# Mixer prologue: layer-norm statistics, reciprocal deviation and first skip product split into two halves of four sequences

A Trainium2 kernel in raw Bass, reviewed for correctness before it was run.

## The reference

~~~python
import numpy as np
import jax
import jax.numpy as jnp
def _softmax(x, axis=-1):
    return jax.nn.softmax(x, axis=axis)
def _gelu(x):
    return jax.nn.gelu(x, approximate=True)
def _silu(x):
    return jax.nn.silu(x)
def _sigmoid(x):
    return jax.nn.sigmoid(x)
def _layernorm(x, axis=-1, eps=1e-05):
    m = jnp.mean(x, axis=axis, keepdims=True)
    v = jnp.var(x, axis=axis, keepdims=True)
    return (x - m) / jnp.sqrt(v + eps)
def _scatter_add(tgt, idx, src, axis=0):
    return tgt.at[idx].add(src)
def _segment_sum(src, seg, n):
    return jax.ops.segment_sum(src, seg, n)
kernel_name = 'mk_flamingo_gated_d2_seqx_r8_1856b7'
def setup_inputs(seed: int=0):
    np.random.seed(seed)
    _w = jnp.asarray
    def _rec_inputs():
        import jax
        import jax.numpy as jnp
        _rk = jax.random.key(seed)
        x = -0.0002928 + 1 * jax.random.normal(jax.random.fold_in(_rk, 1), (8, 128, 256), jnp.float32)
        _lenS = 128 - jax.random.randint(jax.random.fold_in(_rk, 7), (8,), 0, max(1, 128 // 4) + 1, jnp.int32)
        _lenS2 = 128 - jax.random.randint(jax.random.fold_in(_rk, 8), (8,), 0, max(1, 128 // 4) + 1, jnp.int32)
        fside_S2_0 = -0.00337071 + 1.01897 * jax.random.normal(jax.random.fold_in(_rk, 11), (128,), jnp.float32)
        _ctx_2048P = jax.random.normal(jax.random.fold_in(_rk, 12), (8, 16, 256), jnp.float32)
        _ctx_2048c = jax.random.dirichlet(jax.random.fold_in(_rk, 512), 0.3 * jnp.ones((16,), jnp.float32), (8, 128))
        _ctx_2048t = jnp.einsum('bsk,bkd->bsd', _ctx_2048c, _ctx_2048P)
        _ctx_2048t = _ctx_2048t * jax.lax.rsqrt(jnp.mean(jnp.square(_ctx_2048t)) + 1e-12) * 0.953939
        ctx_2048 = 0.000675642 + 1.00031 * (_ctx_2048t + 0.3 * jax.random.normal(jax.random.fold_in(_rk, 612), (8, 128, 256), jnp.float32))
        _validS = jnp.arange(128)[None, :] < _lenS[:, None]
        _validS2 = jnp.arange(128)[None, :] < _lenS2[:, None]
        _causal = jnp.tril(jnp.ones((128, 128), dtype=bool))
        mask_Bx1xSxS_fk0 = jnp.where(jnp.broadcast_to(_validS[:, None, None, :], (8, 1, 128, 128)), -1000000000.0, 0.0).astype(jnp.float32)
        _g = jax.random.normal(jax.random.fold_in(_rk, 9001), (2, 2), jnp.float32)
        _g = jnp.sign(_g) * jnp.maximum(jnp.abs(_g), 1.0) + (_g == 0) * 1.0
        g_xattn = _g[0]
        g_ffn = _g[1]
        return (x, fside_S2_0, ctx_2048, mask_Bx1xSxS_fk0, g_xattn, g_ffn)
    x, fside_S2_0, ctx_2048, mask_Bx1xSxS_fk0, g_xattn, g_ffn = _rec_inputs()
    def _L0_xattn_setup():
        import jax, jax.numpy as jnp
        import numpy as np
        key = jax.random.key(seed)
        ks = jax.random.split(key, 5)
        B, D, L, NH = (2, 128, 256, 8)
        H = D // NH
        return {'v': jax.random.normal(ks[0], (B, D, L), jnp.float32), 'k': jax.random.normal(ks[1], (H, L), jnp.float32) * 0.1, 'bias': jax.random.normal(ks[2], (D,), jnp.float32), 'x1': jax.random.normal(ks[3], (B, D, L), jnp.float32), 'x2': jax.random.normal(ks[4], (B, D, L), jnp.float32), 'num_heads': NH}
    _L0_xattn_all = _L0_xattn_setup()
    _L0_xattn_in = {k: v for k, v in _L0_xattn_all.items() if k in ('k',)}
    del _L0_xattn_all
    def _L0_ffn_setup():
        import jax, jax.numpy as jnp
        import numpy as np
        HIDDEN = 256
        NUM_EXPERTS = 8
        TOP_K = 2
        MOE_INTER = 176
        SHARED_INTER = 704
        def _silu_and_mul(gu):
            i = gu.shape[-1] // 2
            return jax.nn.silu(gu[:, :i]) * gu[:, i:]
        key = jax.random.key(seed)
        ks = jax.random.split(key, 7)
        s = 0.02
        return {'hidden_states': jax.random.normal(ks[0], (2, 256, HIDDEN), dtype=jnp.float32), 'gate_w': jax.random.normal(ks[1], (NUM_EXPERTS, HIDDEN), dtype=jnp.float32) * s, 'shared_gate_w': jax.random.normal(ks[2], (1, HIDDEN), dtype=jnp.float32) * s, 'shared_gate_up_w': jax.random.normal(ks[3], (2 * SHARED_INTER, HIDDEN), dtype=jnp.float32) * s, 'shared_down_w': jax.random.normal(ks[4], (HIDDEN, SHARED_INTER), dtype=jnp.float32) * s, 'w13': jax.random.normal(ks[5], (NUM_EXPERTS, 2 * MOE_INTER, HIDDEN), dtype=jnp.float32) * s, 'w2': jax.random.normal(ks[6], (NUM_EXPERTS, HIDDEN, MOE_INTER), dtype=jnp.float32) * s}
    _L0_ffn_all = _L0_ffn_setup()
    _L0_ffn_in = {k: v for k, v in _L0_ffn_all.items() if k in ('gate_w', 'shared_gate_w', 'shared_gate_up_w', 'shared_down_w', 'w13', 'w2')}
    del _L0_ffn_all
    def _L1_xattn_setup():
        import jax, jax.numpy as jnp
        import numpy as np
        import math
        B, S, HID, H = (2, 256, 256, 32)
        D = HID // H
        AL = 10
        def _rope_tables(seq_len, dim, dtype):
            inv_freq = 1.0 / 10000.0 ** (np.arange(0, dim, 2, dtype=np.float32) / dim)
            t = np.arange(seq_len, dtype=np.float32)
            freqs = np.outer(t, inv_freq)
            emb = np.concatenate([freqs, freqs], -1)
            return (jnp.asarray(np.cos(emb), dtype), jnp.asarray(np.sin(emb), dtype))
        def _rotate_half(x):
            x1, x2 = jnp.split(x, 2, axis=-1)
            return jnp.concatenate([-x2, x1], axis=-1)
        key = jax.random.key(seed)
        ks = jax.random.split(key, 8)
        hidden_states = jax.random.normal(ks[0], (B, S, HID), dtype=jnp.float32)
        adapter = jax.random.normal(ks[1], (B, AL, HID), dtype=jnp.float32)
        causal = jnp.tril(jnp.ones((S, S), dtype=bool))
        attention_mask = jnp.broadcast_to(jnp.where(causal, 0.0, -1000000000.0).astype(jnp.float32)[None, None], (B, 1, S, S))
        scale = 0.02
        Wq = jax.random.normal(ks[2], (HID, HID), dtype=jnp.float32) * scale
        Wk = jax.random.normal(ks[3], (HID, HID), dtype=jnp.float32) * scale
        Wv = jax.random.normal(ks[4], (HID, HID), dtype=jnp.float32) * scale
        Wo = jax.random.normal(ks[5], (HID, HID), dtype=jnp.float32) * scale
        gate = jax.random.normal(ks[6], (1, H, 1, 1), dtype=jnp.float32) * 0.1
        return {'hidden_states': hidden_states, 'attention_mask': attention_mask, 'adapter': adapter, 'Wq': Wq, 'Wk': Wk, 'Wv': Wv, 'Wo': Wo, 'gate': gate}
    _L1_xattn_all = _L1_xattn_setup()
    _L1_xattn_in = {k: v for k, v in _L1_xattn_all.items() if k in ('Wq', 'Wk', 'Wv', 'Wo', 'gate')}
    del _L1_xattn_all
    def _L1_ffn_setup():
        import jax, jax.numpy as jnp
        import numpy as np
        TOPK = 6
        CAP = 128
        ROUTE_SCALE = 1.0
        key = jax.random.key(seed)
        k = jax.random.split(key, 6)
        B, T, C = (2, 256, 256)
        E, H, HS = (64, 32, 64)
        std = 0.01
        return {'x': jax.random.normal(k[0], (B, T, C), jnp.float32), 'w_gate': jax.random.normal(k[1], (C, E), jnp.float32) * std, 'w_shared_up': jax.random.normal(k[2], (C, 2 * HS), jnp.float32) * std, 'w_shared_down': jax.random.normal(k[3], (HS, C), jnp.float32) * std, 'w_up': jax.random.normal(k[4], (E, C, 2 * H), jnp.float32) * std, 'w_down': jax.random.normal(k[5], (E, H, C), jnp.float32) * std}
    _L1_ffn_all = _L1_ffn_setup()
    _L1_ffn_in = {k: v for k, v in _L1_ffn_all.items() if k in ('w_gate', 'w_shared_up', 'w_shared_down', 'w_up', 'w_down')}
    del _L1_ffn_all
    return {'x': x, 'fside_S2_0': fside_S2_0, 'ctx_2048': ctx_2048, 'mask_Bx1xSxS_fk0': mask_Bx1xSxS_fk0, 'g_xattn': g_xattn, 'g_ffn': g_ffn, 'L0_xattn_k': _L0_xattn_in['k'], 'L0_ffn_gate_w': _L0_ffn_in['gate_w'], 'L0_ffn_shared_gate_w': _L0_ffn_in['shared_gate_w'], 'L0_ffn_shared_gate_up_w': _L0_ffn_in['shared_gate_up_w'], 'L0_ffn_shared_down_w': _L0_ffn_in['shared_down_w'], 'L0_ffn_w13': _L0_ffn_in['w13'], 'L0_ffn_w2': _L0_ffn_in['w2'], 'L1_xattn_Wq': _L1_xattn_in['Wq'], 'L1_xattn_Wk': _L1_xattn_in['Wk'], 'L1_xattn_Wv': _L1_xattn_in['Wv'], 'L1_xattn_Wo': _L1_xattn_in['Wo'], 'L1_xattn_gate': _L1_xattn_in['gate'], 'L1_ffn_w_gate': _L1_ffn_in['w_gate'], 'L1_ffn_w_shared_up': _L1_ffn_in['w_shared_up'], 'L1_ffn_w_shared_down': _L1_ffn_in['w_shared_down'], 'L1_ffn_w_up': _L1_ffn_in['w_up'], 'L1_ffn_w_down': _L1_ffn_in['w_down']}
def reference(x, fside_S2_0, ctx_2048, mask_Bx1xSxS_fk0, g_xattn, g_ffn, L0_xattn_k, L0_ffn_gate_w, L0_ffn_shared_gate_w, L0_ffn_shared_gate_up_w, L0_ffn_shared_down_w, L0_ffn_w13, L0_ffn_w2, L1_xattn_Wq, L1_xattn_Wk, L1_xattn_Wv, L1_xattn_Wo, L1_xattn_gate, L1_ffn_w_gate, L1_ffn_w_shared_up, L1_ffn_w_shared_down, L1_ffn_w_up, L1_ffn_w_down):
    import jax
    import jax.numpy as jnp
    def _L0_xattn_ref(v, k, bias, x1, x2, num_heads):
        import jax, jax.numpy as jnp
        import numpy as np
        B, D, L = v.shape
        H = D // num_heads
        fft_size = 2 * L
        vr = v.reshape(B, H, num_heads, L)
        x1r = x1.reshape(B, H, num_heads, L)
        x2r = x2.reshape(B, H, num_heads, L)
        kv = vr[:, :, :, None, :] * x2r[:, :, None, :, :]
        k_f = jnp.fft.rfft(k.astype(jnp.float32), n=fft_size)
        y = jnp.fft.irfft(jnp.fft.rfft(kv, n=fft_size) * k_f[None, :, None, None, :], n=fft_size)[..., :L]
        skip = bias.astype(jnp.float32).reshape(H, num_heads)[None, :, :, None, None]
        y = y + kv * skip
        out = jnp.einsum('bhijl,bhil->bhjl', y, x1r)
        return out.reshape(B, D, L)
    def _L0_ffn_ref(hidden_states, gate_w, shared_gate_w, shared_gate_up_w, shared_down_w, w13, w2):
        import jax, jax.numpy as jnp
        import numpy as np
        HIDDEN = 256
        NUM_EXPERTS = 8
        TOP_K = 2
        MOE_INTER = 176
        SHARED_INTER = 704
        def _silu_and_mul(gu):
            i = gu.shape[-1] // 2
            return jax.nn.silu(gu[:, :i]) * gu[:, i:]
        orig_shape = hidden_states.shape
        x = hidden_states.reshape(-1, orig_shape[-1])
        shared = _silu_and_mul(x @ shared_gate_up_w.T) @ shared_down_w.T
        shared = shared * jax.nn.sigmoid(x @ shared_gate_w.T)
        router_logits = x @ gate_w.T
        probs = jax.nn.softmax(router_logits.astype(jnp.float32), axis=-1)
        routing_weights, selected_experts = jax.lax.top_k(probs, TOP_K)
        combined = jnp.zeros(x.shape, dtype=jnp.float32)
        E = w13.shape[0]
        for e in range(E):
            w_e = jnp.where(selected_experts == e, routing_weights, 0.0).sum(-1)
            h = _silu_and_mul(x @ w13[e].T) @ w2[e].T
            combined = combined + w_e[:, None] * h.astype(jnp.float32)
        out = shared + combined.astype(x.dtype)
        return out.reshape(orig_shape)
    def _L1_xattn_ref(hidden_states, attention_mask, adapter, Wq, Wk, Wv, Wo, gate):
        import jax, jax.numpy as jnp
        import numpy as np
        import math
        B, S, HID, H = (2, 256, 256, 32)
        D = HID // H
        AL = 10
        def _rope_tables(seq_len, dim, dtype):
            inv_freq = 1.0 / 10000.0 ** (np.arange(0, dim, 2, dtype=np.float32) / dim)
            t = np.arange(seq_len, dtype=np.float32)
            freqs = np.outer(t, inv_freq)
            emb = np.concatenate([freqs, freqs], -1)
            return (jnp.asarray(np.cos(emb), dtype), jnp.asarray(np.sin(emb), dtype))
        def _rotate_half(x):
            x1, x2 = jnp.split(x, 2, axis=-1)
            return jnp.concatenate([-x2, x1], axis=-1)
        bsz, q_len, hid = hidden_states.shape
        n_heads = gate.shape[1]
        head_dim = hid // n_heads
        inv_sqrt_d = 1.0 / math.sqrt(head_dim)
        def split_heads(x, length):
            return x.reshape(bsz, length, n_heads, head_dim).transpose(0, 2, 1, 3)
        q = split_heads(hidden_states @ Wq, q_len)
        k = split_heads(hidden_states @ Wk, q_len)
        v = split_heads(hidden_states @ Wv, q_len)
        cos, sin = _rope_tables(q_len, head_dim, q.dtype)
        q = q * cos + _rotate_half(q) * sin
        k = k * cos + _rotate_half(k) * sin
        scores = jnp.einsum('bhqd,bhkd->bhqk', q, k) * inv_sqrt_d
        scores = scores + attention_mask
        scores = jnp.maximum(scores, jnp.finfo(scores.dtype).min)
        w = jax.nn.softmax(scores.astype(jnp.float32), axis=-1).astype(q.dtype)
        attn_output = jnp.einsum('bhqk,bhkd->bhqd', w, v)
        adapter_len = adapter.shape[1]
        a_k = split_heads(adapter @ Wk, adapter_len)
        a_v = split_heads(adapter @ Wv, adapter_len)
        a_scores = jnp.einsum('bhqd,bhkd->bhqk', q, a_k) * inv_sqrt_d
        a_scores = jnp.tanh(gate) * jax.nn.softmax(a_scores.astype(jnp.float32), axis=-1).astype(q.dtype)
        attn_output = attn_output + jnp.einsum('bhqk,bhkd->bhqd', a_scores, a_v)
        attn_output = attn_output.transpose(0, 2, 1, 3).reshape(bsz, q_len, hid)
        return attn_output @ Wo
    def _L1_ffn_ref(x, w_gate, w_shared_up, w_shared_down, w_up, w_down):
        import jax, jax.numpy as jnp
        import numpy as np
        TOPK = 6
        CAP = 128
        ROUTE_SCALE = 1.0
        B, T, C = x.shape
        E = w_gate.shape[1]
        x_flat = x.reshape(-1, C)
        N = x_flat.shape[0]
        su = x_flat @ w_shared_up
        y_s, g_s = jnp.split(su, 2, axis=-1)
        shared = jax.nn.silu(g_s) * y_s @ w_shared_down
        scores = jax.nn.sigmoid(x_flat @ w_gate)
        _, topk_idx = jax.lax.top_k(scores, TOPK)
        w = jnp.take_along_axis(scores, topk_idx, axis=-1)
        w = w / w.sum(-1, keepdims=True) * ROUTE_SCALE
        flat_e = topk_idx.reshape(-1)
        oh = jax.nn.one_hot(flat_e, E, dtype=jnp.int32)
        pos = jnp.take_along_axis(jnp.cumsum(oh, axis=0), flat_e[:, None], axis=1)[:, 0] - 1
        valid = pos < CAP
        pos_c = jnp.where(valid, pos, CAP - 1)
        token_ids = jnp.repeat(jnp.arange(N), TOPK)
        x_disp = jnp.zeros((E, CAP, C), x.dtype).at[flat_e, pos].set(x_flat[token_ids], mode='drop')
        up = jnp.einsum('ecd,edh->ech', x_disp, w_up)
        g_r, v_r = jnp.split(up, 2, axis=-1)
        h_r = jax.nn.silu(g_r) * v_r
        out_r = jnp.einsum('ech,ehd->ecd', h_r, w_down)
        y_ts = out_r[flat_e, pos_c]
        y_ts = jnp.where(valid[:, None], y_ts, 0.0)
        routed = (y_ts.reshape(N, TOPK, C) * w[:, :, None]).sum(axis=1)
        return (shared + routed).reshape(B, T, C)
    x = x + jnp.tanh(g_xattn[0]) * _L0_xattn_ref(_layernorm(x, axis=-1), L0_xattn_k, fside_S2_0, ctx_2048, ctx_2048, 8)
    x = x + jnp.tanh(g_ffn[0]) * _L0_ffn_ref(_layernorm(x, axis=-1), L0_ffn_gate_w, L0_ffn_shared_gate_w, L0_ffn_shared_gate_up_w, L0_ffn_shared_down_w, L0_ffn_w13, L0_ffn_w2)
    x = x + jnp.tanh(g_xattn[1]) * _L1_xattn_ref(_layernorm(x, axis=-1), mask_Bx1xSxS_fk0, ctx_2048, L1_xattn_Wq, L1_xattn_Wk, L1_xattn_Wv, L1_xattn_Wo, L1_xattn_gate)
    x = x + jnp.tanh(g_ffn[1]) * _L1_ffn_ref(_layernorm(x, axis=-1), L1_ffn_w_gate, L1_ffn_w_shared_up, L1_ffn_w_shared_down, L1_ffn_w_up, L1_ffn_w_down)
    return x
_drawn_inputs = setup_inputs
def setup_inputs(seed=0):
    import zlib
    import numpy as np
    out = dict(_drawn_inputs(seed))
    spreads = {'g_ffn': (-1.0, 0.6)}
    factors = {'L0_ffn_gate_w': 8.0,
     'L0_ffn_shared_gate_w': 8.0,
     'L0_ffn_shared_gate_up_w': 8.0,
     'L0_ffn_shared_down_w': 8.0,
     'L0_ffn_w13': 8.0,
     'L0_ffn_w2': 8.0,
     'L1_xattn_Wq': 8.0,
     'L1_xattn_Wk': 8.0,
     'L1_xattn_Wv': 4.247,
     'L1_xattn_Wo': 4.242,
     'L1_xattn_gate': 8.0,
     'L1_ffn_w_gate': 29.182,
     'L1_ffn_w_shared_up': 8.0,
     'L1_ffn_w_shared_down': 8.0,
     'L1_ffn_w_up': 27.696,
     'L1_ffn_w_down': 27.831}
    for name, (base, spread) in spreads.items():
        noise = np.random.default_rng([zlib.crc32(name.encode()), seed]).standard_normal(out[name].shape)
        drawn = base * np.exp(spread * noise) if base else spread * noise
        out[name] = jnp.asarray(drawn.astype(out[name].dtype))
    for name, factor in factors.items():
        out[name] = (out[name] * factor).astype(out[name].dtype)
    return out
~~~

## The kernel before

This version passed the check below.

Parts that the change does not touch are left out, as marked.

~~~python
from contextlib import ExitStack
import numpy as np
import concourse.bass as bass
from concourse import mybir
ALU = mybir.AluOpType
ACT = mybir.ActivationFunctionType
AX_X = mybir.AxisListType.X
F32 = mybir.dt.float32
F32R = mybir.dt.float32r
BF16 = mybir.dt.bfloat16
P = 128
FIRST = 0
SETUP = 7
NSEQ = 8
TOK = 128
C = 256
KC = C // P
EPS = 1e-5
GROUPS = 16
GI = TOK // GROUPS
HIDDEN = 2112
UPW = 2 * HIDDEN
KT = -(-HIDDEN // P)
KLAST = HIDDEN - (KT - 1) * P
TGROUPS = [(g, min(4, KT - g)) for g in range(0, KT, 4)]
NTG = len(TGROUPS)
# ... lines 27 to 31 left out
WCOLS = KC * UPW + KT * C + KC * ROUTE1
DOWN_AT = KC * UPW
ROUTE_AT = DOWN_AT + KT * C
WCHUNK = WCOLS // 16
HEADS = 32
HD = C // HEADS
QUADS = HEADS // 4
ATTNW = 4 * C
LOWEST = -(2.0 - 2.0 ** -10) * 2.0 ** 127
class Steps:
    def __init__(self, eng, sem, base):
        self.eng, self.sem, self.base, self.n = eng, sem, base, 0
    def mark(self, ins):
        ins.then_inc(self.sem, 1)
        self.n += 1
    def wait(self):
        self.eng.wait_ge(self.sem, self.base + self.n)
def settled(eng, passed):
# ... lines 50 to 54 left out
def program(nc, x, ctx_t, toep, bias, gates, head_gate, mask_q, mask_k, w_ffn0, w_attn, w_ffn1,
            ident_d, before_d, rope_d, out):
    with ExitStack() as ctx:
        def sem(name):
            return ctx.enter_context(nc.semaphore(name))
        def sb_in(scope):
            return lambda name, shape, dt=F32: scope.enter_context(nc.sbuf_tensor(name, shape, dt))
        sb = sb_in(ctx)
        ps = ctx.enter_context(nc.psum_tensor("ps", [P, 8, 512], F32))
        X = sb("residual", [P, NSEQ, C])
        CTXT = sb("ctx_t", [P, KC, NSEQ, TOK])
# ... lines 66 to 70 left out
        G = sb("gates", [P, 4])
        TG = sb("tanh_gates", [P, 4])
        HG = sb("head_gate", [P, HEADS])
        THG = sb("tanh_head_gate", [P, HEADS])
# ... lines 75 to 78 left out
        raw = sb("raw_weights", [P, 2, WCHUNK])
        mhalf = sb("minus_half", [P, NSEQ])
        stats = sb("stats", [P, NSEQ, 6])
        mv = sb("mean_var", [P, NSEQ, 2])
        veps = sb("var_eps", [P, NSEQ])
        rstd = sb("rstd", [P, NSEQ])
        with ExitStack() as scope:
            sa = sb_in(scope)
            xn_u = sa("xn_then_skip", [P, NSEQ * C])
            XN = xn_u[:].rearrange("p (b c) -> p b c", b=NSEQ)
            U = xn_u[:].rearrange("p (k b s) -> p k b s", k=KC, b=NSEQ)
            VT = sa("v_t", [P, KC, NSEQ, TOK])
            R = sa("mixed_t", [P, KC, NSEQ, TOK])
            T = sa("toeplitz", [P, 2, C])
            KV = sa("kv", [P, 2, KC, 512])
            Z = sa("z", [P, 2, KC, 512])
            SK = sa("skip_sum", [P, KC * NSEQ * GROUPS])
            bias_b = sa("bias_b", [P, TOK])
            before_f = sa("before_f", [P, P])
        with ExitStack() as scope:
# ... lines 99 to 103 left out
            SG = sf("silu_gate", [P, 4, 256])
            HID = sf("hidden", [P, HIDDEN])
# ... lines 106 to 108 left out
            sel8 = sf("select8", [P, 8])
            neg_max = sf("neg_max", [P, 1])
            ex = sf("exps", [P, E1 + 2])
            ex_sum = sf("exp_sum", [P, 1])
            prob = sf("prob", [P, E1 + 8])
            marked = sf("marked", [P, E1 + 8])
            W = sf("route_w", [P, E1])
            WV = sf("route_w_valid", [P, E1])
            tmp1 = sf("tmp1", [P, E1])
            chosen = sf("chosen", [P, E1], BF16)
            earlier = sf("earlier", [P, E1], BF16)
        with ExitStack() as scope:
            sc = sb_in(scope)
            xa_hi = sc("xa_hi", [P, KC, TOK], F32R)
            xa_lo = sc("xa_lo", [P, KC, TOK], F32R)
            ca_hi = sc("ctx_then_out_t_hi", [P, KC, TOK], F32R)
            ca_lo = sc("ctx_then_out_t_lo", [P, KC, TOK], F32R)
            ot_hi, ot_lo = ca_hi, ca_lo
            T1 = sc("xn_then_rope", [P, 2, HEADS, HD])
            xn_a = T1[:, 0].rearrange("p h d -> p (h d)")
            T2 = sc("rope_sin_then_out", [P, 2, HEADS, HD])
            KAT = sc("ka_t", [P, 2, QUADS, 2, TOK], F32R)
            QT = sc("q_t", [P, 2, QUADS, TOK], F32R)
            VS = sc("v_staged", [P, 2, HEADS, HD])
            MX = sc("row_max", [P, 4, 2, 2, QUADS // 2])
            MXS = sc("max_split", [P, 4, 2, 2, QUADS])
            MXT = sc("max_t", [P, TOK], F32R)
            mask_q_sb = sc("mask_q", [P, 2, TOK])
            mask_raw = sc("mask_raw", [P, 2, TOK])
            mask_hi = sc("mask_hi", [P, 2, TOK], F32R)
            mask_lo = sc("mask_lo", [P, 2, TOK], F32R)
            PR = sc("probs", [P, 4, 4, TOK])
            den = sc("den", [P, 2, HEADS])
            QS = sc("q_stack", [P, HEADS, 32])
            KS = sc("k_stack", [P, HEADS, 32])
            AS = sc("a_stack", [P, HEADS, 32])
            QB = sc("q_blocks", [P, QUADS, 4, TOK], F32R)
            V9 = sc("v_ones", [P, 2, 2, HEADS, HD + 1])
        in_x = [sem("in_x0"), sem("in_x1")]
        in_ctx, in_const, in_late = sem("in_ctx"), sem("in_const"), sem("in_late")
        in_toep = [sem("in_toep0"), sem("in_toep1")]
        in_raw = [sem("in_raw0"), sem("in_raw1")]
        chunk_hi, chunk_lo, later_lo = sem("chunk_hi"), sem("chunk_lo"), sem("later_lo")
        consts = sem("consts")
        passed = sem("passed")
        gates_ready = sem("gates_ready")
        out_stored = sem("out_stored")
        a_steps, a_var, a_rstd, a_xn = sem("a_steps"), sem("a_var"), sem("a_rstd"), sem("a_xn")
        a_xt, a_vt = sem("a_xt"), sem("a_vt")
        a_kv, a_y, a_zread, a_red = sem("a_kv"), sem("a_y"), sem("a_zread"), sem("a_red")
        a_skip, a_u, a_rt, a_res = sem("a_skip"), sem("a_u"), sem("a_rt"), sem("a_res")
        a_rsum = sem("a_rsum")
        def split_hi(act, slot, landed, dst, width):
            act.wait_ge(in_raw[slot], 16 * landed)
            act.copy(dst, raw[:, slot, 0:width]).then_inc(chunk_hi, 1)
        def split_lo(eng, slot, n1, dst, hi, width, done):
            eng.wait_ge(chunk_hi, n1)
            eng.tensor_tensor(dst, raw[:, slot, 0:width], hi.bitcast(F32), ALU.subtract).then_inc(done, 1)
        def mixer_sync(sp):
            sp.dma_start(X[:, 0:4, :], x[0:4].rearrange("b s c -> s b c")).then_inc(in_x[0], 16)
            sp.dma_start(X[:, 4:8, :], x[4:8].rearrange("b s c -> s b c")).then_inc(in_x[1], 16)
            sp.dma_start(ident[:], ident_d).then_inc(in_const, 16)
            sp.dma_start(CTXT[:], ctx_t.rearrange("p (k b s) -> p k b s", k=KC, b=NSEQ)).then_inc(in_ctx, 16)
            sp.dma_start(bias_b[:], bias.partition_broadcast(P)).then_inc(in_const, 16)
            sp.dma_start(G[:], gates.partition_broadcast(P)).then_inc(in_const, 16)
            sp.dma_start(HG[:], head_gate.partition_broadcast(P)).then_inc(in_const, 16)
            sp.dma_start(rope[:], rope_d.rearrange("p (a b d) -> p a b d", a=2, b=2)).then_inc(in_const, 16)
            sp.dma_start(before_f[:], before_d).then_inc(in_const, 16)
            with sp.Fori(0, GROUPS // 2) as i:
                for par in range(2):
                    h = 2 * i + par
                    sp.wait_ge(a_y, h + 1)
                    sp.dma_start(T[:, par, :], toep[h]).then_inc(in_toep[par], 16)
                    sp.wait_ge(chunk_lo, h + 1)
                    sp.dma_start(raw[:, par, 0:WCHUNK], w_ffn0[h]).then_inc(in_raw[par], 16)
            sp.wait_ge(a_res, 4)
            sp.dma_start(wa_raw[:], w_attn.rearrange("p (k n) -> p k n", k=KC)).then_inc(in_late, 16)
        def mixer_scalar(act):
            act.wait_ge(in_const, 16 * 6)
            act.activation(TG[:], G[:], ACT.Tanh).then_inc(gates_ready, 1)
            act.activation(THG[:], HG[:], ACT.Tanh).then_inc(gates_ready, 1)
            for n in range(4):
                act.wait_ge(a_xt, n + 1)
                act.copy(VT[:, :, 2 * n:2 * n + 2, :],
                         ps[:, n, :].rearrange("p (k b s) -> p k b s", k=KC, b=2)).then_inc(a_vt, 1)
            with act.Fori(0, GROUPS // 2) as i:
                for par in range(2):
                    h = 2 * i + par
                    split_hi(act, par, i + 1, w_hi[:, bass.ds(h * WCHUNK, WCHUNK)], WCHUNK)
        def mixer_gpsimd(pool):
            pool.wait_ge(a_var, 1)
            pool.tensor_tensor(rstd[:], veps[:], mhalf[:], ALU.pow).then_inc(a_rstd, 1)
            pool.wait_ge(a_vt, 4)
            pool.wait_ge(in_ctx, 16)
            with pool.Fori(0, GROUPS // 2) as i:
                for par in range(2):
                    h = 2 * i + par
                    pool.wait_ge(a_y, h + 1)
                    for mb in range(KC):
                        v = VT[:, mb, :, bass.ds(h * GI, GI)].unsqueeze(3).to_broadcast([P, NSEQ, GI, GI])
                        k = CTXT[:, mb, :, bass.ds(h * GI, GI)].unsqueeze(2).to_broadcast([P, NSEQ, GI, GI])
                        pool.tensor_tensor(
                            KV[:, par, mb, :].rearrange("p (b i j) -> p b i j", b=NSEQ, i=GI), v, k, ALU.mult,
                        ).then_inc(a_kv, 1)
            pool.wait_ge(a_skip, 1)
            pool.tensor_tensor(
                U[:].rearrange("p k b (h j) -> p (k b h) j", j=GI),
                CTXT[:].rearrange("p k b (h j) -> p (k b h) j", j=GI),
                SK[:].unsqueeze(2).to_broadcast([P, KC * NSEQ * GROUPS, GI]), ALU.mult).then_inc(a_u, 1)
        def mixer_tensor(pe):
            pe.sem_inc(a_y, 2)
            pe.sem_inc(a_zread, 2)
            pe.wait_ge(in_const, 16 * 6)
            for n in range(4):
                pe.wait_ge(a_xn, 2 * n + 2)
                for kb in range(KC):
                    for b2 in range(2):
                        at = (kb * 2 + b2) * TOK
                        mm = pe.transpose(ps[:, n, at:at + TOK], XN[:, 2 * n + b2, kb * P:(kb + 1) * P], ident[:])
                mm.then_inc(a_xt, 1)
            with pe.Fori(0, GROUPS // 2) as i:
                for par in range(2):
                    h = 2 * i + par
                    y0, y1 = ps[:, 4 + 2 * par, :], ps[:, 5 + 2 * par, :]
                    pe.wait_ge(in_toep[par], 16 * i + 16)
                    pe.wait_ge(a_kv, 2 * h + 2)
                    pe.wait_ge(a_zread, h + 1)
                    pe.matmul(y0, T[:, par, 0:P], KV[:, par, 0, :], start=True, stop=True)
                    pe.matmul(y1, T[:, par, P:C], KV[:, par, 0, :], start=True, stop=False)
                    pe.matmul(y1, T[:, par, 0:P], KV[:, par, 1, :], start=False, stop=True).then_inc(a_y, 1)
            for n in range(4):
                pe.wait_ge(a_rsum, n + 1)
                for b2 in range(2):
                    for lb in range(KC):
                        at = b2 * C + lb * P
                        mm = pe.transpose(ps[:, n, at:at + P], R[:, lb, 2 * n + b2, :], ident[:])
                mm.then_inc(a_rt, 1)
        def mixer_vector(dve):
            st = Steps(dve, a_steps, 0)
            dve.sem_inc(chunk_lo, 2)
            dve.memset(mhalf[:], -0.5).then_inc(consts, 1)
            dve.memset(ones_bf[:], 1.0).then_inc(consts, 1)
            for b in range(NSEQ):
                dve.wait_ge(in_x[b // 4], 16)
                st.mark(dve.bn_stats(stats[:, b, :], X[:, b, :]))
            for b in range(NSEQ):
                dve.wait_ge(a_steps, b + 1)
                st.mark(dve.bn_aggr(mv[:, b, :], stats[:, b, :]))
            st.wait()
            dve.tensor_scalar(veps[:], mv[:, :, 1], EPS, None, ALU.add).then_inc(a_var, 1)
            dve.wait_ge(a_rstd, 1)
            for b in range(NSEQ):
                dve.tensor_scalar(XN[:, b, :], X[:, b, :], mv[:, b, 0:1], rstd[:, b:b + 1],
                                  ALU.subtract, ALU.mult).then_inc(a_xn, 1)
            dve.wait_ge(in_const, 16 * 6)
            dve.tensor_copy(ident_r[:], ident[:]).then_inc(consts, 1)
            dve.tensor_copy(before[:], before_f[:]).then_inc(consts, 1)
            dve.wait_ge(a_vt, 4)
            dve.wait_ge(in_ctx, 16)
            st.mark(dve.tensor_tensor(U[:], VT[:], CTXT[:], ALU.mult))
            st.wait()
            flat = "p k b s -> p (k b) s"
            st.mark(dve.tensor_tensor(U[:].rearrange(flat), U[:].rearrange(flat),
                                      bias_b[:].unsqueeze(1).to_broadcast([P, KC * NSEQ, TOK]), ALU.mult))
            st.wait()
            dve.tensor_reduce(SK[:], U[:].rearrange("p k b (h j) -> p (k b h) j", j=GI), AX_X, ALU.add
                              ).then_inc(a_skip, 1)
            with dve.Fori(0, GROUPS // 2) as i:
                for par in range(2):
                    h = 2 * i + par
                    dve.wait_ge(a_y, 2 + h + 1)
                    for lb in range(KC):
                        x1 = CTXT[:, lb, :, bass.ds(h * GI, GI)].unsqueeze(3).to_broadcast([P, NSEQ, GI, GI])
                        four = "p (b i j) -> p b i j"
                        ins = dve.tensor_tensor(
                            Z[:, par, lb, :].rearrange(four, b=NSEQ, i=GI),
                            ps[:, 4 + 2 * par + lb, :].rearrange(four, b=NSEQ, i=GI), x1, ALU.mult)
                    ins.then_inc(a_zread, 1)
                    split_lo(dve, par, h + 1, w_lo[:, bass.ds(h * WCHUNK, WCHUNK)],
                             w_hi[:, bass.ds(h * WCHUNK, WCHUNK)], WCHUNK, chunk_lo)
                    dve.wait_ge(a_zread, 2 + h + 1)
                    for lb in range(KC):
                        dve.tensor_reduce(R[:, lb, :, bass.ds(h * GI, GI)],
                                          Z[:, par, lb, :].rearrange("p (b i j) -> p b j i", b=NSEQ, i=GI),
                                          AX_X, ALU.add).then_inc(a_red, 1)
            dve.wait_ge(a_u, 1)
            dve.wait_ge(a_red, 2 * GROUPS)
            for n in range(4):
                two = slice(2 * n, 2 * n + 2)
                dve.tensor_tensor(R[:, :, two, :], R[:, :, two, :], U[:, :, two, :], ALU.add).then_inc(a_rsum, 1)
            dve.wait_ge(gates_ready, 2)
            for n in range(4):
                dve.wait_ge(a_rt, n + 1)
                xs = X[:, 2 * n:2 * n + 2, :].rearrange("p b c -> p (b c)")
                dve.scalar_tensor_tensor(xs, ps[:, n, :], TG[:, 0:1], xs, ALU.mult, ALU.add).then_inc(a_res, 1)
        class Norm:
            STEPS = 2
            def __init__(self, tag, xn):
                self.steps, self.var, self.rstd, self.xn_ready = (
                    sem(f"{tag}_norm_steps"), sem(f"{tag}_var"), sem(f"{tag}_rstd"), sem(f"{tag}_xn"))
                self.xn = xn
            def stats(self, dve, b):
                dve.bn_stats(stats[:, 0, :], X[:, b, :]).then_inc(self.steps, 1)
            def aggregate(self, dve, b):
                dve.wait_ge(self.steps, self.STEPS * b + 1)
                settled(dve, passed)
                dve.bn_aggr(mv[:, 0, :], stats[:, 0, :]).then_inc(self.steps, 1)
            def variance(self, dve, b):
                dve.wait_ge(self.steps, self.STEPS * b + 2)
                dve.tensor_scalar(veps[:, 0:1], mv[:, 0, 1:2], EPS, None, ALU.add).then_inc(self.var, 1)
            def scale(self, dve, b):
                dve.wait_ge(self.rstd, b + 1)
                dve.tensor_scalar(self.xn, X[:, b, :], mv[:, 0, 0:1], rstd[:, 0:1],
                                  ALU.subtract, ALU.mult).then_inc(self.xn_ready, 1)
            def vector(self, dve, b, xn_free):
                self.stats(dve, b)
                self.aggregate(dve, b)
                self.variance(dve, b)
                xn_free()
                self.scale(dve, b)
            def gpsimd(self, pool, b):
                pool.wait_ge(self.var, b + 1)
                pool.tensor_tensor(rstd[:, 0:1], veps[:, 0:1], mhalf[:, 0:1], ALU.pow).then_inc(self.rstd, 1)
        class Ffn:
            def __init__(self, layer):
                tag = f"f{layer}"
                self.layer = layer
                self.norm = Norm(tag, xn_f[:])
                self.xt, self.xh, self.xl = sem(f"{tag}_xt"), sem(f"{tag}_xh"), sem(f"{tag}_xl")
                self.logit, self.neg, self.exps = sem(f"{tag}_logit"), sem(f"{tag}_neg"), sem(f"{tag}_exps")
                self.w_ready, self.chosen, self.pos = sem(f"{tag}_w_ready"), sem(f"{tag}_chosen"), sem(f"{tag}_pos")
                self.valid, self.up, self.used = sem(f"{tag}_valid"), sem(f"{tag}_up"), sem(f"{tag}_used")
                self.silu, self.weighted, self.ht = sem(f"{tag}_silu"), sem(f"{tag}_weighted"), sem(f"{tag}_ht")
                self.hh, self.hl, self.down = sem(f"{tag}_hh"), sem(f"{tag}_hl"), sem(f"{tag}_down")
                self.res, self.rsteps, self.pread = sem(f"{tag}_res"), sem(f"{tag}_rsteps"), sem(f"{tag}_pread")
                if layer == 0:
                    self.units = [(2 * I0 * n, 2 * I0, I0 * n, I0) for n in range(12)]
                    self.need = [3, 6, 9, 12, 12]
                    self.order = ["u0", "u1", "u2", "u3", "u4", "T0", "u5", "u6", "u7", "T1", "u8", "D0", "u9",
                                  "u10", "T2", "u11", "D1", "X", "T3", "D2", "T4", "R", "D3", "D4"]
                    self.tg = 1
                    self.nroute = ROUTE0
                else:
                    self.units = [(512 * n, 512, 256 * n, 256) for n in range(8)] + [(4096, 128, 2048, 64)]
                    self.need = [2, 4, 6, 8, 9]
                    self.order = ["u0", "u1", "P", "u2", "u3", "T0", "u4", "u5", "T1", "D0", "u6", "u7", "T2", "u8",
                                  "X", "D1", "T3", "D2", "T4", "R", "D3", "D4"]
                    self.tg = 3
                    self.nroute = ROUTE1
                self.nu = len(self.units)
# ... lines 359 to 392 left out
            RSTEPS = (7, 8)
            def r_vector(self, dve, b):
# ... lines 395 to 397 left out
                if self.layer == 0:
                    dve.wait_ge(self.logit, b + 1)
                    settled(dve, passed)
                    st.mark(dve.max(top8[:], ps[:, 7, C:C + E0]))
                    st.wait()
                    dve.tensor_scalar(neg_max[:], top8[:, 0:1], -1.0, None, ALU.mult).then_inc(self.neg, 1)
                    dve.wait_ge(self.exps, 2 * b + 2)
                    st.mark(dve.reciprocal(tmp1[:, 0:1], ex_sum[:]))
                    st.mark(dve.tensor_scalar(tmp1[:, 1:2], ex[:, E0:E0 + 1], 1.0, None, ALU.add))
                    st.wait()
                    st.mark(dve.tensor_scalar(prob[:, 0:n], ex[:, 0:n], tmp1[:, 0:1], None, ALU.mult))
                else:
                    dve.wait_ge(self.exps, b + 1)
                    st.mark(dve.tensor_scalar(tmp1[:], ex[:, 0:n], 1.0, None, ALU.add))
                    st.wait()
                    st.mark(dve.reciprocal(prob[:, 0:n], tmp1[:]))
                st.wait()
                settled(dve, passed)
                st.mark(dve.max(top8[:], prob[:, 0:n]))
                st.wait()
                st.mark(dve.tensor_copy(sel8[:, 0:top], top8[:, 0:top]))
                st.wait()
                settled(dve, passed)
                st.mark(dve.match_replace(marked[:, 0:width], sel8[:], prob[:, 0:width], -3.0))
                st.wait()
                if self.layer == 0:
                    dve.reciprocal(W[:, n:n + 1], tmp1[:, 1:2]).then_inc(self.pread, 1)
                    dve.scalar_tensor_tensor(W[:, 0:n], marked[:, 0:n], -2.0, prob[:, 0:n],
                                             ALU.is_lt, ALU.mult).then_inc(self.w_ready, 1)
                else:
                    st.mark(dve.scalar_tensor_tensor(W[:], marked[:, 0:n], -2.0, prob[:, 0:n],
                                                     ALU.is_lt, ALU.mult))
                    st.wait()
                    st.mark(dve.reduce_sum(ex_sum[:], W[:], axis=AX_X))
                    st.wait()
                    st.mark(dve.reciprocal(tmp1[:, 0:1], ex_sum[:]))
                    st.wait()
                    dve.tensor_scalar(W[:], W[:], tmp1[:, 0:1], None, ALU.mult).then_inc(self.w_ready, 1)
                    dve.tensor_scalar(chosen[:], marked[:, 0:n], -2.0, None, ALU.is_lt).then_inc(self.chosen, 1)
                assert st.n == self.RSTEPS[self.layer], st.n
            def p_tensor(self, pe, b):
# ... lines 439 to 443 left out
            def p_vector(self, dve, b):
# ... lines 445 to 447 left out
                dve.scalar_tensor_tensor(WV[:], ps[:, 7, 384:384 + E1], float(CAP), W[:],
                                         ALU.is_lt, ALU.mult).then_inc(self.valid, 1)
                dve.tensor_tensor(earlier[:], earlier[:], chosen[:], ALU.add).then_inc(self.pread, 1)
            def bank_turn(self, u):
                if u >= 4:
# ... lines 453 to 482 left out
            def u_vector(self, dve, b, u):
# ... lines 484 to 489 left out
                if self.layer == 0:
                    e = E0 if u < 4 else u - 4
                    dve.scalar_tensor_tensor(self.hid_of(u), self.silu_of(u), W[:, e:e + 1], self.parts(u)[1],
                                             ALU.mult, ALU.mult).then_inc(self.used, 1)
                else:
                    dve.tensor_tensor(self.hid_of(u), self.silu_of(u), self.parts(u)[1], ALU.mult
                                      ).then_inc(self.used, 1)
            def u_gpsimd(self, pool, b, u):
# ... lines 498 to 500 left out
                h = self.hid_of(u)
                pool.tensor_tensor(h, h, WV[:, 8 * u:8 * u + 8].unsqueeze(2).to_broadcast([P, 8, I1]), ALU.mult
                                   ).then_inc(self.weighted, 1)
            def ht_turn(self, g):
# ... lines 505 to 547 left out
            def res_vector(self, dve, b):
                dve.wait_ge(self.down, 1 + b + 1)
                dve.scalar_tensor_tensor(X[:, b, :], ps[:, 6, 0:C], TG[:, self.tg:self.tg + 1], X[:, b, :],
                                         ALU.mult, ALU.add).then_inc(self.res, 1)
            def tensor(self, pe):
                pe.sem_inc(self.used, self.nu)
# ... lines 554 to 579 left out
                body(NSEQ - 1, True)
            def scalar(self, act, beside=None):
                self.x_scalar(act, 0)
                self.r_scalar(act, 0)
# ... lines 584 to 599 left out
            def vector(self, dve):
# ... lines 601 to 605 left out
                dve.wait_ge(consts, 6 if self.layer == 0 else 8)
                self.norm.vector(dve, 0, lambda: None)
                self.x_vector(dve, 0)
                self.r_vector(dve, 0)
# ... lines 610 to 627 left out
                body(NSEQ - 1, True)
            def gpsimd(self, pool, beside=None):
                self.norm.gpsimd(pool, 0)
                if beside:
# ... lines 632 to 643 left out
        class Attention:
            FX, FQK, FV, FA, FQT0, FQT1, FKT0, FAT0, FKT1, FAT1 = range(10)
            TWO_MAXIMA = (6, 7, 9, 10)
# ... lines 647 to 681 left out
            def no_out_scalar(self, act, b):
                self.filled(act, self.half_out(b), 1)
                for s in self.mread:
                    act.sem_inc(s, 1)
            def fill_ready(self, pe, half, f):
                pe.wait_ge(self.mread[f % 2], 1 + half + f // 2)
                return ps[:, 6 + f % 2, :]
            def filled(self, eng, half, f):
                eng.wait_ge(self.mdone, 2 * half + f + 1)
                return ps[:, 6 + f % 2, :]
            def used_up(self, eng, half, f):
                eng.wait_ge(self.mread[f % 2], 1 + half + f // 2 + 1)
            @staticmethod
            def max_heads(k):
# ... lines 696 to 699 left out
            def query_blocks_sync(self, sp, b, par, part):
                quads = slice(4 * part, 4 * part + 4)
                if b is not FIRST:
                    sp.wait_ge(self.sk, 16 * (b - 1) + 8 * (part + 1))
# ... lines 704 to 767 left out
            def project_x_tensor(self, pe, b, f, lo, width):
                half = self.half_front(b)
                self.used_up(pe, half, self.FX)
                bank = self.fill_ready(pe, half, f)
                for kc in range(KC):
                    mm = split3(pe, bank[:, 0:width], xa_hi[:, kc, :], xa_lo[:, kc, :],
# ... lines 774 to 779 left out
            def turn_tensor(self, pe, b, fills):
                half = self.half_front(b)
                for f in fills:
                    if f in (self.FAT0, self.FAT1):
                        self.used_up(pe, half, self.FA)
                        stack, g0 = AS, 4 * (f == self.FAT1)
                    elif f in (self.FQT0, self.FQT1):
                        pe.wait_ge(self.qkl, 2 * b + 1)
                        stack, g0 = QS, 4 * (f == self.FQT1)
                    else:
                        pe.wait_ge(self.qkl, 2 * b + 2)
                        stack, g0 = KS, 4 * (f == self.FKT1)
                    bank = self.fill_ready(pe, half, f)
                    for q in range(4):
                        g = g0 + q
# ... lines 795 to 797 left out
            def sq_tensor(self, pe, b, par, k):
# ... lines 799 to 806 left out
                r, g0 = self.max_heads(k)
                rows = slice(32 * r, 32 * r + 32)
                pe.wait_ge(self.sqread, 16 * b + k + 1)
                for j in range(2):
# ... lines 811 to 926 left out
            def adapter_scalar(self, act, b):
                if b is not FIRST:
                    self.filled(act, self.half_front(b - 1), self.FA)
                if not isinstance(b, int) or b > 2:
                    self.filled(act, self.half_out(b - 3), 1)
                act.copy(ca_hi[:], CTXT[:, :, b, :]).then_inc(self.ch, 1)
            def mask_scalar(self, act, b, par):
                act.wait_ge(self.mask_kept, b + 1)
# ... lines 935 to 958 left out
            def turn_scalar(self, act, b, par, fills):
                for f in fills:
                    bank = self.filled(act, self.half_front(b), f)
                    four = "p (q s) -> p q s"
                    g0 = 4 * (f in (self.FAT1, self.FQT1, self.FKT1))
                    if f in (self.FQT0, self.FQT1):
                        dst = QT[:, par, g0:g0 + 4, :]
                    else:
                        dst = KAT[:, par, g0:g0 + 4, int(f in (self.FAT0, self.FAT1)), :]
                    act.copy(dst, bank.rearrange(four, q=4)).then_inc(self.mread[f % 2], 1)
            def max_scalar(self, act, b):
                act.wait_ge(self.mxt, b + 1)
# ... lines 971 to 1035 left out
            RSTEPS, OSTEPS = 2, 5
# ... lines 1037 to 1047 left out
            def rope_vector(self, dve, b):
# ... lines 1049 to 1051 left out
                sin = rope[:, 1].unsqueeze(2).to_broadcast([P, 2, HEADS, HD])
                st.mark(dve.tensor_tensor(T1[:], qk, rope[:, 0].unsqueeze(2).to_broadcast([P, 2, HEADS, HD]), ALU.mult))
                st.mark(dve.tensor_tensor(T2[:, :, :, 0:mid], qk[:, :, :, mid:HD], sin[:, :, :, 0:mid], ALU.mult))
                dve.tensor_tensor(T2[:, :, :, mid:HD], qk[:, :, :, 0:mid], sin[:, :, :, mid:HD], ALU.mult
                                  ).then_inc(self.mread[self.FQK % 2], 1)
                assert st.n == self.RSTEPS, st.n
            def sq_vector(self, dve, b, par, k):
# ... lines 1059 to 1066 left out
                for j in range(2):
                    ins = dve.tensor_tensor_reduce(bank[:, 256 * j:256 * j + P], bank[:, 256 * j:256 * j + P],
                                                   mask_q_sb[:, par, :], 1.0, LOWEST, ALU.add, ALU.max,
                                                   MX[:, r, part, 0, at + j:at + j + 1])
                ins.then_inc(self.sqread, 1)
            def max_vector(self, dve, b):
                dve.wait_ge(self.sqread, 2 + 16 * (b + 1))
                parts = MXS[:].rearrange("p t h w n -> p w (t h) n")
                mx = MX[:].rearrange("p t h a g -> p (t h) (a g)")
                dve.tensor_scalar(parts[:, 0].bitcast(F32R), mx, -1.0, None, ALU.mult).then_inc(self.msteps, 1)
                dve.wait_ge(self.msteps, b + 1)
                dve.scalar_tensor_tensor(parts[:, 1], mx, -1.0, parts[:, 0], ALU.mult, ALU.subtract
                                         ).then_inc(self.maxed, 1)
            def out_vector(self, dve, b, part):
# ... lines 1081 to 1088 left out
                if part == 1:
                    dve.wait_ge(self.osteps, done + 2)
                    dve.tensor_tensor(den[:, 1, :], den[:, 1, :], THG[:], ALU.mult).then_inc(self.osteps, 1)
                    dve.tensor_tensor(o1, outs[0][:, :, 0:HD], dens[0], ALU.mult).then_inc(self.osteps, 1)
                    dve.wait_ge(self.osteps, done + 3)
                    dve.tensor_tensor(o2, outs[1][:, :, 0:HD], dens[1], ALU.mult).then_inc(self.osteps, 1)
                if part == 2:
                    dve.wait_ge(self.osteps, done + 5)
                    dve.tensor_tensor(o1, o1, o2, ALU.add).then_inc(self.onorm, 1)
            def turned_out_vector(self, dve, b):
                flat = "p k s -> p (k s)"
# ... lines 1100 to 1103 left out
            def residual_vector(self, dve, b):
                bank = self.filled(dve, self.half_out(b), 1)
                dve.scalar_tensor_tensor(X[:, b, :], bank[:, 0:C], TG[:, 2:3], X[:, b, :], ALU.mult, ALU.add
                                         ).then_inc(self.mread[1], 1)
            def vector(self, dve):
                dve.wait_ge(ffn0.res, 1 + NSEQ)
                self.norm.vector(dve, FIRST, lambda: None)
                self.x_vector(dve, FIRST)
                self.rope_vector(dve, FIRST)
                self.adapter_keys_vector(dve, FIRST)
                dve.wait_ge(self.qkl, 2)
                self.norm.vector(dve, 1, lambda: None)
                for k in range(16):
                    self.sq_vector(dve, FIRST, 0, k)
# ... lines 1118 to 1122 left out
                self.adapter_keys_vector(dve, 1)
                self.norm.stats(dve, 2)
                self.norm.aggregate(dve, 2)
                self.norm.variance(dve, 2)
                def body(b, par, out, maxima, front, stats_ahead):
                    for k in range(16):
# ... lines 1129 to 1146 left out
                        if k == 13 and stats_ahead:
                            self.norm.stats(dve, b + 3)
                        if k == 14 and stats_ahead:
                            self.norm.aggregate(dve, b + 3)
# ... lines 1151 to 1167 left out
            def rope_gpsimd(self, pool, b):
                self.used_up(pool, self.half_front(b), self.FQK)
                pool.tensor_tensor(T1[:], T1[:], T2[:], ALU.add).then_inc(self.roped, 1)
            def values_gpsimd(self, pool, b, par):
                self.used_up(pool, self.half_front(b), self.FV)
# ... lines 1173 to 1177 left out
            def adapter_gpsimd(self, pool, b):
                pool.wait_ge(self.ch, b + 1)
                pool.tensor_tensor(ca_lo[:], CTXT[:, :, b, :], ca_hi[:].bitcast(F32), ALU.subtract
                                   ).then_inc(self.cl, 1)
            def bound_mask_gpsimd(self, pool, b, par):
                pool.wait_ge(self.mask_in[par], 32 * (b // 2 + 1) if isinstance(b, int) else 16 * (b - par) + 32)
                settled(pool, passed)
                pool.tensor_scalar(mask_raw[:, par, :], mask_raw[:, par, :], LOWEST, None, ALU.max
                                   ).then_inc(self.mask_kept, 1)
            def mask_gpsimd(self, pool, b, par):
# ... lines 1188 to 1270 left out
def layouts(inp):
# ... lines 1272 to 1283 left out
    k_pad = np.concatenate([np.zeros((GROUPS, C - 1), k.dtype), k], 1)
    toep = k_pad[:, C - 1 - np.arange(P)[:, None] + np.arange(C)[None, :]]
    gu = f["L0_ffn_shared_gate_up_w"]
    up = [gu[SHARED0 * t + I0 * n:SHARED0 * t + I0 * (n + 1)] for n in range(4) for t in range(2)]
# ... lines 1288 to 1317 left out
def kernel(**inputs):
# ... lines 1319 to 1322 left out
    args = {n: nc.dram_tensor(f"in_{n}", a.shape, mybir.dt.from_np(a.dtype), kind="ExternalInput").ap()
            for n, a in arrays.items()}
    out = nc.dram_tensor("out_0", (NSEQ, TOK, C), F32, kind="ExternalOutput").ap()
# ... lines 1326 to 1329 left out
~~~

## The change

The change lets the mixer go on from the statistics of the first four sequences to their `rstd` while the second input DMA is still landing. VectorE takes statistics, aggregates and forms `veps` for each half. GpSimd raises each half to the power −0.5 as it arrives, and VectorE scales the sequences once the matching half of `rstd` is ready. The skip product `U = VT * CTXT` is also split, so that its first half runs while ScalarE is still copying the last transposed values out of PSUM.

~~~diff
--- before.py
+++ after.py
@@ -195,10 +195,12 @@
                 for par in range(2):
                     h = 2 * i + par
                     split_hi(act, par, i + 1, w_hi[:, bass.ds(h * WCHUNK, WCHUNK)], WCHUNK)
         def mixer_gpsimd(pool):
-            pool.wait_ge(a_var, 1)
-            pool.tensor_tensor(rstd[:], veps[:], mhalf[:], ALU.pow).then_inc(a_rstd, 1)
+            for half in range(2):
+                pool.wait_ge(a_var, half + 1)
+                four = slice(4 * half, 4 * half + 4)
+                pool.tensor_tensor(rstd[:, four], veps[:, four], mhalf[:, four], ALU.pow).then_inc(a_rstd, 1)
             pool.wait_ge(a_vt, 4)
             pool.wait_ge(in_ctx, 16)
             with pool.Fori(0, GROUPS // 2) as i:
                 for par in range(2):
@@ -247,26 +249,33 @@
             st = Steps(dve, a_steps, 0)
             dve.sem_inc(chunk_lo, 2)
             dve.memset(mhalf[:], -0.5).then_inc(consts, 1)
             dve.memset(ones_bf[:], 1.0).then_inc(consts, 1)
+            for half in range(2):
+                four = range(4 * half, 4 * half + 4)
+                dve.wait_ge(in_x[half], 16)
+                for b in four:
+                    st.mark(dve.bn_stats(stats[:, b, :], X[:, b, :]))
+                for b in four:
+                    dve.wait_ge(a_steps, 8 * half + b - four[0] + 1)
+                    st.mark(dve.bn_aggr(mv[:, b, :], stats[:, b, :]))
+                st.wait()
+                dve.tensor_scalar(veps[:, 4 * half:4 * half + 4], mv[:, 4 * half:4 * half + 4, 1], EPS, None,
+                                  ALU.add).then_inc(a_var, 1)
             for b in range(NSEQ):
-                dve.wait_ge(in_x[b // 4], 16)
-                st.mark(dve.bn_stats(stats[:, b, :], X[:, b, :]))
-            for b in range(NSEQ):
-                dve.wait_ge(a_steps, b + 1)
-                st.mark(dve.bn_aggr(mv[:, b, :], stats[:, b, :]))
-            st.wait()
-            dve.tensor_scalar(veps[:], mv[:, :, 1], EPS, None, ALU.add).then_inc(a_var, 1)
-            dve.wait_ge(a_rstd, 1)
-            for b in range(NSEQ):
+                if b % 4 == 0:
+                    dve.wait_ge(a_rstd, b // 4 + 1)
                 dve.tensor_scalar(XN[:, b, :], X[:, b, :], mv[:, b, 0:1], rstd[:, b:b + 1],
                                   ALU.subtract, ALU.mult).then_inc(a_xn, 1)
             dve.wait_ge(in_const, 16 * 6)
             dve.tensor_copy(ident_r[:], ident[:]).then_inc(consts, 1)
             dve.tensor_copy(before[:], before_f[:]).then_inc(consts, 1)
-            dve.wait_ge(a_vt, 4)
             dve.wait_ge(in_ctx, 16)
-            st.mark(dve.tensor_tensor(U[:], VT[:], CTXT[:], ALU.mult))
+            dve.wait_ge(a_xt, 4)
+            for half in range(2):
+                four = slice(4 * half, 4 * half + 4)
+                dve.wait_ge(a_vt, 2 * half + 2)
+                st.mark(dve.tensor_tensor(U[:, :, four, :], VT[:, :, four, :], CTXT[:, :, four, :], ALU.mult))
             st.wait()
             flat = "p k b s -> p (k b) s"
             st.mark(dve.tensor_tensor(U[:].rearrange(flat), U[:].rearrange(flat),
                                       bias_b[:].unsqueeze(1).to_broadcast([P, KC * NSEQ, TOK]), ALU.mult))
~~~

## The check

The check is the build for the chip, then a run in the instruction-level simulator with its race detector on. The run must end, and the outputs must be finite and agree with the reference within bounds. The ways it can end:

A. it passes
B. a data race: two accesses to the same memory (SBUF, PSUM or DRAM) that nothing orders, a PSUM bank conflict among them
C. a semaphore race: a wait that different increments can meet, or an increment or clear that is not ordered with a wait and can change what the wait sees
D. deadlock or hang: instructions wait on each other for ever, whether the build finds the cycle, the simulator stops, or the run times out
E. NaN or inf turns up in an output or on the way
F. wrong values: finite, but they differ from the reference by more than the check allows
G. a read of memory that was never written or still holds another tile's data, or an access out of bounds
H. the build refuses the kernel: no space, an operand or instruction that the hardware rules do not allow, or a check of the builder such as low-precision accumulation
I. the chip stops the program with an error

## The review, before the run

The riskiest place is the aliased buffer `xn_u`, seen as `XN` [b, c] and as `U` [k, b, s]. The half-0 write `U[:, :, 0:4, :]` covers columns 0–511 and 1024–1535. Those are `XN` sequences 0, 1, 4 and 5, so the first half of `U` overwrites part of the second half of `XN`. Waiting only for `a_vt >= 2` would not cover PE's transposes of sequences 4 and 5. The change adds `dve.wait_ge(a_xt, 4)` ahead of the loop. `a_xt` rises once per `n`, on the last transpose of that group, so 4 means that every read of `XN` is finished. PE itself waits for `a_xn` up to 8, which also orders the old `XN` writes. Closed.

`VT`: ScalarE writes sequences 2n and 2n+1 and then increments `a_vt`. Half 0 reads sequences 0–3 after `a_vt >= 2`, and half 1 reads 4–7 after `a_vt >= 4`. During half 0 ScalarE may write `VT[:, :, 4:6, :]`, columns 512–767 and 1536–1791. These interleave with the read columns 0–511 and 1024–1535 but share no byte. A detector that used bounding ranges would complain. However, the passing version already has such a pair: VectorE adds into `R[:, :, two, :]` while PE transposes the previous pair of `R`. The same form should be accepted here.

`a_steps`: half 0 marks four `bn_stats` (1–4) and four `bn_aggr` (5–8). The aggregates wait for 1, 2, 3 and 4, and `st.wait()` waits for 8. In half 1 the statistics mark 9–12. The aggregate waits `8 * half + b - four[0] + 1` give 9, 10, 11 and 12 for b = 4..7, and the final wait is 16. The two `U` products mark 17 and 18. `st.wait()` then needs 18 before the in-place bias multiply, so both halves are complete. The bias multiply marks 19, and its wait follows the counter. Only VectorE increments this semaphore, in order.

`a_var` and `a_rstd`: VectorE increments `a_var` twice, after the waits for 8 and 16. GpSimd waits for 1 and then 2, and increments `a_rstd` twice. VectorE waits for 1 at b = 0 and for 2 at b = 4. Each semaphore has one incrementing engine, so an early count cannot come from the wrong half.

`veps`, `rstd`: GpSimd reads `veps[:, 0:4]` while VectorE may write `veps[:, 4:8]`, which is disjoint. The later `Norm` reuses column 0, after VectorE has passed both `a_rstd` waits.

`mhalf`: GpSimd relies on VectorE's in-order completion ahead of the `a_var` increment, exactly as before. The memset is still first.

`mv`, `stats`: half 1 writes rows 4–7 only. Every `mv` scalar read by the scaling follows the wait for 16.

`X`: the wait `in_x[half]` matches the two DMAs of four sequences. All later reads of `X` follow both waits.

Deadlock: no cycle was found. GpSimd's second `pow` needs only `in_x[1]` and VectorE's own statistics. `a_xt` needs `a_xn = 8` and `in_const = 96`, and VectorE has issued all eight scalings before it waits. ScalarE's copies do not depend on `U`.

PSUM banks and flags are untouched. The transposes still use banks 0–3, which ScalarE alone reads here.

Shapes: `mv[:, 4 * half:4 * half + 4, 1]` is [P, 4] against `veps` [P, 4]. The `U`, `VT` and `CTXT` slices are all [P, 2, 4, 128], a form already used for `R` and `U`. The name `four` is a range, then a slice, then a string, and each is assigned before use.

Numerics: the operations and values are the same per element, with no reduction regrouped. All operands start at partition 0.

The place deserving least trust is the half-0 `U` write over `XN`, and the direct `a_xt` wait closes it.

A 94%, B 2.5%, C 1%, D 0.7%, E 0.3%, F 0.7%, G 0.3%, H 0.4%, I 0.1%.

Forecast: A

## The result

The version passed the check.

## Which parts matter

Each of these was run through the same check:

- the change without its part at lines 199 to 200 (from `pool.wait_ge(a_var, 1)`) of the kernel before: read memory that it had not written, or went out of bounds ("RuntimeError: Attempt to read data for sbuf tensor var_eps (id: 25) accessed memory that's partially uninitialized")
- the change without its part at lines 251 to 260 (from `for b in range(NSEQ):`) of the kernel before: read memory that it had not written, or went out of bounds ("RuntimeError: Attempt to read data for sbuf tensor rstd (id: 26) accessed memory that's uninitialized")
- the change without its part at lines 266 to 268 (from `dve.wait_ge(a_vt, 4)`) of the kernel before: passed the check

## Why

The version passed the check, so the points below explain a result that is known. The two failing runs with a part left out bear on the first of them; the rest come mainly from the code.

**The `veps`/`rstd` handshake.** VectorE writes `veps` four columns at a time and raises `a_var` once per half. GpSimd mirrors this with `pool.wait_ge(a_var, half + 1)` and reads only `veps[:, four]`. VectorE then scales behind `dve.wait_ge(a_rstd, b // 4 + 1)`, taken at b = 0 and b = 4. One engine raises each semaphore, so the count 1 can only mean the first half.

Two runs show that both sides must change together.
- With the old GpSimd lines, one wait for `a_var` at 1 is followed by a read of all of `veps[:]`. The simulator stopped with "partially uninitialized" on `var_eps`. This agrees with columns 4–7 not yet being written.
- With the old VectorE lines, `a_var` rises once, so GpSimd fills only columns 0–3 of `rstd` and then waits for `a_var` at 2. VectorE passes `a_rstd` at 1 and goes on to scale all eight sequences with no further wait. The run stopped on an "uninitialized" read of `rstd`, which fits the scaling of sequence 4. By the code, GpSimd's unmet wait for `a_var` at 2 would otherwise have hung the run, but the run stopped before that showed.

**The counts on `a_steps`.** Half 0 marks 1–4 for `bn_stats` and 5–8 for `bn_aggr`. Half 1 marks 9–12 and 13–16. The wait `8 * half + b - four[0] + 1` gives 1–4, then 9–12, so each aggregate waits for its own statistics. Keeping the old `b + 1` would have given 5–8 in half 1. `st.wait()` at the end of half 0 has already met those values, so the aggregates would no longer wait for `stats` (not run). The two products mark 17 and 18, and `st.wait()` follows `st.n`, so the in-place bias product waits for both.

**`U` over `XN`.** Both are views of `xn_u`. The half-0 product writes columns 0–511 and 1024–1535, and the latter hold sequences 4 and 5 of `XN`. PE reads those in its third group of transposes. `a_vt` at 2 shows only that the first two groups are done. The line `dve.wait_ge(a_xt, 4)` supplies the missing order. By this count 3 would cover the transposes that half 0 overwrites (not run); 4 covers every transpose. Without that line, the half-0 write and those transposes would be unordered (not run).

**`VT` during the first half.** ScalarE may still be writing sequences 4–7 while VectorE reads 0–3. The two interleave by block but share no byte, and the race detector accepted them.

**What is not settled.** The third run restored the old unsplit product behind `dve.wait_ge(a_vt, 4)` and passed. It shows that this split is not needed for a right result and that the statistics split stands without it. It does not test the `a_xt` wait, because ScalarE raises `a_vt` to 4 only after waiting for `a_xt` at 4, so the old wait already covered every transpose. No timing is shown.

## On a chip

The pass says nothing of the time gained: splitting adds VectorE and GpSimd instructions, and the Trainium skill's "VectorE: DVE Perf Modes" gives VectorE's SBUF-source operations a fixed extra cost per instruction. Whether the earlier start outweighs that on a chip is open; no timing was shown.

## The review in hindsight

The forecast was right. The deciding step was to lay the two views of `xn_u` over each other in columns and find that "the first half of `U` overwrites part of the second half of `XN`". It then showed that `a_vt >= 2` does not cover those transposes and that `dve.wait_ge(a_xt, 4)` does.

The `a_steps` count was worked through with real values for both halves. The `a_var`/`a_rstd` paragraph matched each increment to its wait on both engines, and the two failing part-runs show that this handshake depends on both sides.

The suspicion that the detector might reject the interleaved `VT` accesses was closed by a comparable `R` pair in the version that had passed, and the result bears that out. No real flaw was found.

## What to carry to other kernels

When a producer and a consumer on different engines are split into halves, change the increments, the waits and the slices on both sides together. The two runs with one side left whole each read memory that had not been written. A part-run that passes shows that its part is not needed to pass this check; it does not test a wait inside that part if the older code had a stronger wait in its place.
